# Reordering of the late part of each pipeline step on four engines: x2 split and transposed copies, output projection, hidden, gate and modulation stages, last near groups and Pool adds

A Trainium2 kernel in raw Bass, reviewed for correctness before it was run.

## The reference

~~~python
import numpy as np
import jax
import jax.numpy as jnp
def _softmax(x, axis=-1):
    return jax.nn.softmax(x, axis=axis)
def _gelu(x):
    return jax.nn.gelu(x, approximate=True)
def _silu(x):
    return jax.nn.silu(x)
def _sigmoid(x):
    return jax.nn.sigmoid(x)
def _layernorm(x, axis=-1, eps=1e-05):
    m = jnp.mean(x, axis=axis, keepdims=True)
    v = jnp.var(x, axis=axis, keepdims=True)
    return (x - m) / jnp.sqrt(v + eps)
def _scatter_add(tgt, idx, src, axis=0):
    return tgt.at[idx].add(src)
def _segment_sum(src, seg, n):
    return jax.ops.segment_sum(src, seg, n)
kernel_name = 'mk_cond_resid_d2_seqx_r4_7d1b5f'
def setup_inputs(seed: int=0):
    np.random.seed(seed)
    _w = jnp.asarray
    def _rec_inputs():
        import jax
        import jax.numpy as jnp
        _rk = jax.random.key(seed)
        x = 7.22e-05 + 1 * jax.random.normal(jax.random.fold_in(_rk, 1), (32, 256, 256), jnp.float32)
        _lenS = 256 - jax.random.randint(jax.random.fold_in(_rk, 7), (32,), 0, max(1, 256 // 4) + 1, jnp.int32)
        _lenS2 = 256 - jax.random.randint(jax.random.fold_in(_rk, 8), (32,), 0, max(1, 256 // 4) + 1, jnp.int32)
        fside_BxSxS_0 = 4.13588e-05 + 0.999923 * jax.random.normal(jax.random.fold_in(_rk, 11), (32, 256, 256), jnp.float32)
        itok_B_0_5 = jax.random.randint(jax.random.fold_in(_rk, 12), (32,), 0, 6, jnp.int32)
        condB_tauraws = -5.74692 + 0.777674 * jax.random.normal(jax.random.fold_in(_rk, 13), (32,), jnp.float32)
        cond_256 = -0.000235209 + 0.019331 * jax.random.normal(jax.random.fold_in(_rk, 14), (32, 64), jnp.float32)
        condB_bn2 = jnp.zeros((32,), jnp.float32)
        cond_1024 = -4.10585e-05 + 0.0199478 * jax.random.normal(jax.random.fold_in(_rk, 16), (32, 256), jnp.float32)
        return (x, fside_BxSxS_0, itok_B_0_5, condB_tauraws, cond_256, condB_bn2, cond_1024)
    x, fside_BxSxS_0, itok_B_0_5, condB_tauraws, cond_256, condB_bn2, cond_1024 = _rec_inputs()
    def _L0_cond_setup():
        import jax, jax.numpy as jnp
        import numpy as np
        B, S, D = (8, 256, 256)
        NUM_STAGES = 6
        key = jax.random.key(seed)
        k1, k2, k3, k4, k5 = jax.random.split(key, 5)
        return {'query': jax.random.normal(k1, (B, S, D), dtype=jnp.float32), 'key': jax.random.normal(k2, (B, S, D), dtype=jnp.float32), 'value': jax.random.normal(k3, (B, S, D), dtype=jnp.float32), 'braak_embed': jax.random.normal(k4, (NUM_STAGES, D), dtype=jnp.float32), 'braak_stages': jax.random.randint(k5, (B,), 0, NUM_STAGES, dtype=jnp.int64)}
    _L0_cond_all = _L0_cond_setup()
    _L0_cond_in = {k: v for k, v in _L0_cond_all.items() if k in ('braak_embed',)}
    del _L0_cond_all
    def _L1_cond_setup():
        import jax, jax.numpy as jnp
        import numpy as np
        import math
        B, T, E, D = (4, 512, 256, 4)
        def _tau_init(t):
            a = 0.1 ** (1.0 / max(t - 1, 1))
            tt = -math.log(max(a, 1e-10))
            return math.log(math.exp(tt) - 1 + 1e-10)
        def causal_ema(b, tau_raw):
            alpha = jnp.exp(-jax.nn.softplus(tau_raw)).astype(b.dtype)
            def step(h, bt):
                h = alpha * h + bt
                return (h, h)
            h0 = jnp.zeros((b.shape[0], b.shape[2]), b.dtype)
            _, hs = jax.lax.scan(step, h0, jnp.swapaxes(b, 0, 1))
            return jnp.swapaxes(hs, 0, 1)
        key = jax.random.key(seed)
        ks = jax.random.split(key, 10)
        s = 0.02
        return {'x': jax.random.normal(ks[0], (B, T, E), jnp.float32), 'tau_ctx': jnp.float32(_tau_init(max(T // 2, 4))), 'tau_raws': jnp.array([_tau_init(max(T // 2 ** i, 2)) for i in range(D)], jnp.float32), 'Wg': jax.random.normal(ks[1], (E, 2 * E), jnp.float32) * s, 'bg': jnp.full((E,), -0.5, jnp.float32), 'Wn1': jax.random.normal(ks[2], (E // 4, E), jnp.float32) * s, 'bn1': jnp.zeros((E // 4,), jnp.float32), 'Wn2': jax.random.normal(ks[3], (D, E // 4), jnp.float32) * s, 'bn2': jnp.zeros((D,), jnp.float32), 'blend': jax.random.normal(ks[4], (D, E), jnp.float32) * s, 'Wsoma': jax.random.normal(ks[5], (E, E), jnp.float32) * s, 'bsoma': jnp.zeros((E,), jnp.float32), 'Wtemp': jax.random.normal(ks[6], (E, E), jnp.float32) * s, 'btemp': jnp.zeros((E,), jnp.float32), 'Wout': jax.random.normal(ks[7], (E, E), jnp.float32) * s, 'gamma': jnp.ones((E,), jnp.float32), 'beta': jnp.zeros((E,), jnp.float32)}
    _L1_cond_all = _L1_cond_setup()
    _L1_cond_in = {k: v for k, v in _L1_cond_all.items() if k in ('tau_ctx', 'Wg', 'bg', 'Wn1', 'bn1', 'Wsoma', 'bsoma', 'Wtemp', 'btemp', 'Wout', 'gamma', 'beta')}
    del _L1_cond_all
    return {'x': x, 'fside_BxSxS_0': fside_BxSxS_0, 'itok_B_0_5': itok_B_0_5, 'condB_tauraws': condB_tauraws, 'cond_256': cond_256, 'condB_bn2': condB_bn2, 'cond_1024': cond_1024, 'L0_cond_braak_embed': _L0_cond_in['braak_embed'], 'L1_cond_tau_ctx': _L1_cond_in['tau_ctx'], 'L1_cond_Wg': _L1_cond_in['Wg'], 'L1_cond_bg': _L1_cond_in['bg'], 'L1_cond_Wn1': _L1_cond_in['Wn1'], 'L1_cond_bn1': _L1_cond_in['bn1'], 'L1_cond_Wsoma': _L1_cond_in['Wsoma'], 'L1_cond_bsoma': _L1_cond_in['bsoma'], 'L1_cond_Wtemp': _L1_cond_in['Wtemp'], 'L1_cond_btemp': _L1_cond_in['btemp'], 'L1_cond_Wout': _L1_cond_in['Wout'], 'L1_cond_gamma': _L1_cond_in['gamma'], 'L1_cond_beta': _L1_cond_in['beta']}
def reference(x, fside_BxSxS_0, itok_B_0_5, condB_tauraws, cond_256, condB_bn2, cond_1024, L0_cond_braak_embed, L1_cond_tau_ctx, L1_cond_Wg, L1_cond_bg, L1_cond_Wn1, L1_cond_bn1, L1_cond_Wsoma, L1_cond_bsoma, L1_cond_Wtemp, L1_cond_btemp, L1_cond_Wout, L1_cond_gamma, L1_cond_beta):
    import jax
    import jax.numpy as jnp
    def _L0_cond_ref(query, key, value, braak_embed, braak_stages):
        import jax, jax.numpy as jnp
        import numpy as np
        B, S, D = (8, 256, 256)
        NUM_STAGES = 6
        bias = braak_embed[braak_stages][..., None]
        q = query + bias
        attn = jnp.einsum('bsd,btd->bst', q, key)
        attn = jax.nn.softmax(attn, axis=-1)
        return jnp.einsum('bst,btd->bsd', attn, value)
    def _L1_cond_ref(x, tau_ctx, tau_raws, Wg, bg, Wn1, bn1, Wn2, bn2, blend, Wsoma, bsoma, Wtemp, btemp, Wout, gamma, beta):
        import jax, jax.numpy as jnp
        import numpy as np
        import math
        B, T, E, D = (4, 512, 256, 4)
        def _tau_init(t):
            a = 0.1 ** (1.0 / max(t - 1, 1))
            tt = -math.log(max(a, 1e-10))
            return math.log(math.exp(tt) - 1 + 1e-10)
        def causal_ema(b, tau_raw):
            alpha = jnp.exp(-jax.nn.softplus(tau_raw)).astype(b.dtype)
            def step(h, bt):
                h = alpha * h + bt
                return (h, h)
            h0 = jnp.zeros((b.shape[0], b.shape[2]), b.dtype)
            _, hs = jax.lax.scan(step, h0, jnp.swapaxes(b, 0, 1))
            return jnp.swapaxes(hs, 0, 1)
        ctx = causal_ema(x, tau_ctx)
        gate_in = jnp.concatenate([x, ctx], axis=-1)
        wg = jax.nn.sigmoid(jnp.einsum('btc,ec->bte', gate_in, Wg) + bg)
        gated = x * wg
        h1 = jax.nn.gelu(jnp.einsum('btc,hc->bth', x, Wn1) + bn1, approximate=False)
        mod = 0.5 + jax.nn.sigmoid(jnp.einsum('bth,dh->btd', h1, Wn2) + bn2)
        traces = jax.vmap(lambda tau, m: causal_ema(gated * m[..., None], tau))(tau_raws, jnp.moveaxis(mod, -1, 0))
        blend_w = jax.nn.softmax(blend, axis=0)
        temporal = jnp.einsum('dbtc,dc->btc', traces, blend_w)
        gate = jax.nn.sigmoid(jnp.einsum('btc,ec->bte', temporal, Wtemp) + btemp)
        soma = jax.nn.gelu(jnp.einsum('btc,ec->bte', x, Wsoma) + bsoma, approximate=False)
        out = jnp.einsum('btc,ec->bte', soma * gate, Wout)
        mu = out.mean(-1, keepdims=True)
        var = out.var(-1, keepdims=True)
        return (out - mu) / jnp.sqrt(var + 1e-05) * gamma + beta
    x = x + _L0_cond_ref(x, fside_BxSxS_0, fside_BxSxS_0, L0_cond_braak_embed, itok_B_0_5)
    x = x + _L1_cond_ref(x, L1_cond_tau_ctx, condB_tauraws, L1_cond_Wg, L1_cond_bg, L1_cond_Wn1, L1_cond_bn1, cond_256, condB_bn2, cond_1024, L1_cond_Wsoma, L1_cond_bsoma, L1_cond_Wtemp, L1_cond_btemp, L1_cond_Wout, L1_cond_gamma, L1_cond_beta)
    return x
_drawn_inputs = setup_inputs
def setup_inputs(seed=0):
    import zlib
    import numpy as np
    out = dict(_drawn_inputs(seed))
    spreads = {'condB_bn2': (0.0, 2.0),
     'L1_cond_bg': (-0.5, 0.6),
     'L1_cond_bn1': (0.0, 2.0),
     'L1_cond_bsoma': (0.0, 0.1),
     'L1_cond_btemp': (0.0, 0.508),
     'L1_cond_gamma': (1.0, 0.2),
     'L1_cond_beta': (0.0, 0.1)}
    factors = {'condB_tauraws': 8.0, 'cond_256': 8.0, 'cond_1024': 64.0, 'L1_cond_Wn1': 8.0}
    for name, (base, spread) in spreads.items():
        noise = np.random.default_rng([zlib.crc32(name.encode()), seed]).standard_normal(out[name].shape)
        drawn = base * np.exp(spread * noise) if base else spread * noise
        out[name] = jnp.asarray(drawn.astype(out[name].dtype))
    for name, factor in factors.items():
        out[name] = (out[name] * factor).astype(out[name].dtype)
    return out
~~~

## The kernel before

This version passed the check below.

Parts that the change does not touch are left out, as marked.

~~~python
from contextlib import ExitStack
import concourse.bass as bass
from concourse import mybir
F32 = mybir.dt.float32
F32R = mybir.dt.float32r
I32 = mybir.dt.int32
ALU = mybir.AluOpType
ACT = mybir.ActivationFunctionType
AX_X = mybir.AxisListType.X
P = 128
def build(nc, x_pos, f_pos, x_chn, f_chn, stage, tau, wn2T, bn2, blendT, embed, tau_ctx, wgT, bg, wn1T, bn1, wsT, bs,
          wtT, bt, woT, gamma, beta, out):
    PAIRS, _, NB, ST, D = x_pos.shape
    _, _, CT, _, S = x_chn.shape
    B = PAIRS * NB
    NT = blendT.shape[1]
    NH = wn1T.shape[1]
    NSTAGE = embed.shape[0]
    CH = 16
    REP = P // NT
    KT = S // (REP * CH)
    N = NB * S
    CHN = N // CH
    EPS = 1e-5
    HC = CH // 2
    GROUPS = [(j,) for j in range(HC)] + [(j, j + 1) for j in range(HC, CH, 2)]
    NG = len(GROUPS)
    def width(j):
        return max((CH - j + 1) // 2 * 2, HC)
    NPROD = 4
    NADD = CH - 1
    FAR_AFTER = 9
    bias_d = nc.dram_tensor("bias_rows", (PAIRS, NB, S), F32, kind="Internal").ap()
    with ExitStack() as ctx:
        def sb(name, shape, dt=F32):
            return ctx.enter_context(nc.sbuf_tensor(name, shape, dt))
        def sem(name):
            return ctx.enter_context(nc.semaphore(name))
# ... lines 39 to 41 left out
        Wn1T = sb("Wn1T", [P, CT, P])
        Wn2T = sb("Wn2T", [P, REP, NT])
        WsT = sb("WsT", [P, CT, D])
        WtT = sb("WtT", [P, CT, D])
# ... lines 46 to 50 left out
        btC = sb("btC", [P, CT])
        bn1C = sb("bn1C", [P, 1])
        bn2C = sb("bn2C", [P, 1])
        tauC = sb("tauC", [P, 1])
        alphaC = sb("alphaC", [P, 1])
# ... lines 56 to 76 left out
        Wgh, Wgl = sb("Wgh", [P, CT, D], F32R), sb("Wgl", [P, CT, D], F32R)
        Wn1h, Wn1l = sb("Wn1h", [P, CT, P], F32R), sb("Wn1l", [P, CT, P], F32R)
        Wsh, Wsl = sb("Wsh", [P, CT, D], F32R), sb("Wsl", [P, CT, D], F32R)
        negHalf = sb("negHalf", [P, NB * ST])
# ... lines 81 to 83 left out
        kT = sb("kT", [P, CT, NB, S])
        bias = sb("bias", [P, NB, S])
        qT = sb("qT", [P, CT, NB, S])
        prob = sb("prob", [P, NB, ST, S])
# ... lines 88 to 94 left out
        x2T = sb("x2T", [P, CT, NB, S])
        x2h, x2l = sb("x2h", [P, CT, NB, S], F32R), sb("x2l", [P, CT, NB, S], F32R)
        cxT = sb("cxT", [P, CT, NB, S])
        h1 = sb("h1", [P, N])
        thM = sb("thM", [P, N])
        mN = sb("mN", [P, NB * ST, NT])
        ms = sb("ms", [P, 2, N], F32R)
# ... lines 102 to 121 left out
        wide = prod[:, :, :, :].rearrange("p i t n -> p (i t n)").rearrange("p (j d) -> p j d", d=D)
        assert NPROD * CT * N == CH * D and CH % NPROD == 0
        nearP = [ctx.enter_context(nc.psum_tensor(f"nearP{i}", [P, CT, N], F32)) for i in range(2)]
        work = [ctx.enter_context(nc.psum_tensor(f"work{i}", [P, 2, N], F32)) for i in range(2)]
# ... lines 126 to 150 left out
        x2b_pool = sem("x2b_pool")
        x2T_ps, x2T_sb = sem("x2T_ps"), sem("x2T_sb")
        x2h_sb, x2l_dv = sem("x2h_sb"), sem("x2l_dv")
        cx_dv = sem("cx_dv")
        h1_ps, h1_sb = sem("h1_ps"), sem("h1_sb")
        g_ps, thG_sb, g_dv = sem("g_ps"), sem("thG_sb"), sem("g_dv")
        m_ps, thM_sb, ms_dv = sem("m_ps"), sem("thM_sb"), sem("ms_dv")
        mN_ps, mN_sb = sem("mN_ps"), sem("mN_sb")
        lv_pool = sem("lv_pool")
# ... lines 160 to 170 left out
        NLOAD = 13 + 2 * REP
        NLATE = 2 + REP
        NZERO = 7
# ... lines 174 to 176 left out
        def steps(eng, body):
# ... lines 178 to 181 left out
            with eng.Fori(0, (PAIRS - 4) // 2) as i:
                body(i * 2 + 1, True, True, True, True, 0, i + 1)
                body(i * 2 + 2, True, True, True, True, 1, i + 1)
            for s in range(PAIRS - 3, PAIRS + 1):
                peeled(s)
        block = ctx.enter_context(nc.Block())
        @block.sync
        def _(sp):
            def load_xT(pair):
                sp.dma_start(xT[:, :, :, :], x_chn[pair]).then_inc(xT_in, 16)
            def load_bias(pair):
                sp.dma_start(bias[:, :, :], bias_d[pair].partition_broadcast(P)).then_inc(bias_in, 16)
            def load_kT(pair):
                sp.dma_start(kT[:, :, :, :], f_chn[pair]).then_inc(kT_in, 16)
# ... lines 196 to 214 left out
            for r in range(REP):
                sp.dma_start(tauC[r * NT:(r + 1) * NT, :], tau.rearrange("(n o) -> n o", o=1)).then_inc(w_in, 16)
                sp.dma_start(bn2C[r * NT:(r + 1) * NT, :], bn2.rearrange("(n o) -> n o", o=1)).then_inc(w_in, 16)
            assert len(loads) + 2 * REP == NLOAD
            sp.wait_ge(c_zero, NZERO)
            sp.dma_start(Wn1T[:, :, 0:NH], wn1T.rearrange("(t p) n -> p t n", p=P)).then_inc(w_late, 16)
            sp.dma_start(bn1C[0:NH, :], bn1.rearrange("(n o) -> n o", o=1)).then_inc(w_late, 16)
            for r in range(REP):
                sp.dma_start(Wn2T[0:NH, r, :], wn2T).then_inc(w_late, 16)
            load_kn(0)
            load_xn(0)
# ... lines 226 to 254 left out
        def _(pool):
            pool.memset(ident[:, :], 0.0).then_inc(c_zero, 1)
            pool.memset(zeros[:, :], 0.0).then_inc(c_zero, 1)
            pool.memset(Wn1T[:, :, :], 0.0).then_inc(c_zero, 1)
            pool.memset(Wn2T[:, :, :], 0.0).then_inc(c_zero, 1)
            pool.memset(bn1C[:, :], 0.0).then_inc(c_zero, 1)
            pool.memset(read[:, :, :], 0.0).then_inc(c_zero, 1)
            pool.memset(negHalf[:, :], -0.5).then_inc(c_zero, 1)
# ... lines 263 to 275 left out
            def queries(pair):
# ... lines 277 to 279 left out
                pool.tensor_tensor(qT[:, :, :, :], xT[:, :, :, :],
                                   bias[:, :, :].unsqueeze(1).to_broadcast([P, CT, NB, S]),
                                   ALU.add).then_inc(q_pool, 1)
            queries(0)
            def body(s, n, a, r, z, pa, h):
                pr = 1 - pa
                def add(j):
                    if not r:
                        return
# ... lines 289 to 291 left out
                    elif j > 1:
                        need(pool, near_pool, s * NADD + j - 1)
                    d = acc[:, pr].rearrange("p t (c k) -> p t c k", k=CH)[:, :, :, j:CH]
                    src = prod[:, j % NPROD, :, 0:CHN * (CH - j)].rearrange("p t (c k) -> p t c k", k=CH - j)
                    pool.tensor_tensor(d, d, src, ALU.add).then_inc(near_pool, 1)
                    if j == FAR_AFTER:
                        need(pool, far_sb, (s + 1) * 2)
                        need(pool, near_pool, s * NADD + j)
                        pool.tensor_tensor(acc[:, pr], acc[:, pr], farT[:, :, :], ALU.add)\
                            .then_inc(far_pool, 1)
                for j in range(1, 5):
                    add(j)
                if n:
                    queries(s + 2)
                for j in range(5, 8):
                    add(j)
                if z:
                    tail(s)
                for j in range(8, 10):
                    add(j)
                if a:
                    need(pool, x2_dv, (s + 2) * 4)
                    if z:
                        need(pool, y_dv, s * 4)
                    bb = betaB[:, :].unsqueeze(1).to_broadcast([P, NB * ST, D])
                    pool.tensor_tensor(x2b[:, pa].rearrange("p b t d -> p (b t) d"),
                                       x2n[:, :, :, :].rearrange("p b t d -> p (b t) d"), bb,
                                       ALU.add).then_inc(x2b_pool, 1)
                for j in range(10, 12):
                    add(j)
                if a:
                    need(pool, mN_sb, s + 2)
                    if r:
                        need(pool, st_ps, (s + 1) * 4)
                    each = [P, NB * ST, P // CH, NT]
                    pool.tensor_tensor(lv[:, :, :, :], mN[:, :, :].unsqueeze(2).to_broadcast(each),
                                       leave[:, :, :].unsqueeze(1).to_broadcast(each),
                                       ALU.mult).then_inc(lv_pool, 1)
                for j in range(12, CH):
                    add(j)
            def tail(s):
                need(pool, var_dv, s)
                pool.tensor_tensor(rstd[:, :], varE[:, :], negHalf[:, :], ALU.pow).then_inc(rstd_pool, 1)
            steps(pool, body)
        @block.scalar
        def _(act):
            act.wait_ge(w_in, 16 * NLOAD)
            act.activation(alphaC[:, :], tauC[:, :], ACT.Exp).then_inc(c_exp, 1)
            act.activation(alphaX[:, :], tauX[:, :], ACT.Exp).then_inc(c_exp, 1)
            act.wait_ge(c_blmax, 1)
            for t in range(CT):
                act.activation(blT[:, t, :], blT[:, t, :], ACT.Exp, bias=blM[:, t:t + 1],
                               accum_out=blS[:, t:t + 1]).then_inc(c_blexp, 1)
            act.wait_ge(c_const, 1)
            def body(s, n, a, r, z, pa, h):
                pr = 1 - pa
                def exps(b):
                    need(act, negmax_dv, (s + 1) * 2 + b + 1)
                    if b == 0 and r:
                        need(act, rowinv_dv, s + 1)
                    for t in range(ST):
                        act.activation(prob[:, b, t, :], work[0][:, b, t * S:(t + 1) * S], ACT.Exp,
                                       bias=negmax[:, b, t:t + 1],
                                       accum_out=rowsum[:, b, t:t + 1]).then_inc(prob_sb, 1)
                if a:
                    exps(0)
                if r:
                    for b in range(NB):
                        need(act, gn_ps, s * 2 + b + 1)
                        act.copy(gn[:, b].rearrange("p t d -> p (t d)"), work[1][:, b, :]).then_inc(gn_sb, 1)
                if a:
                    exps(1)
                if z:
                    for t in range(CT):
                        need(act, tg_ps, (s - 1) * 2 + t + 1)
                        act.activation(thT[:, t, :], work[1][:, t, :], ACT.Tanh, bias=btC[:, t:t + 1],
                                       scale=0.5).then_inc(tg_sb, 1)
                if a:
                    for t in range(ST):
                        need(act, pT_ps, (s + 1) * 2 + t + 1)
                        act.copy(probT[:, t].rearrange("p b s -> p (b s)"), work[0][:, t, :]).then_inc(pT_sb, 1)
                if r:
                    for t in range(CT):
                        need(act, far_ps, s * 2 + t + 1)
                        if t == 0:
                            need(act, far_pool, s)
                        act.copy(farT[:, t, :], work[1][:, t, :]).then_inc(far_sb, 1)
                if r:
                    for t in range(CT):
                        need(act, soma_ps, s * 2 + t + 1)
                        act.activation(soma[:, pr, t, :], work[1][:, t, :], ACT.Gelu,
                                       bias=bsC[:, t:t + 1]).then_inc(soma_sb, 1)
                if a:
                    for t in range(CT):
                        need(act, x2T_ps, (s + 1) * 2 + t + 1)
                        act.copy(x2h[:, t].rearrange("p b s -> p (b s)"), work[0][:, t, :]).then_inc(x2h_sb, 1)
                        act.copy(x2T[:, t].rearrange("p b s -> p (b s)"), work[0][:, t, :]).then_inc(x2T_sb, 1)
                if a:
                    need(act, h1_ps, s + 2)
                    act.activation(h1[:, :], work[0][:, 0, :], ACT.Gelu, bias=bn1C[:, 0:1]).then_inc(h1_sb, 1)
                if z:
                    for b in range(NB):
                        need(act, o_ps, (s - 1) * 2 + b + 1)
                        if b == 0:
                            need(act, y_dv, (s - 1) * 4)
                        act.copy(cen[:, b * ST:(b + 1) * ST, :].rearrange("p t d -> p (t d)"),
                                 work[1][:, b, :]).then_inc(o_sb, 1)
                if a:
                    for t in range(CT):
                        need(act, g_ps, (s + 1) * 2 + t + 1)
                        act.activation(thG[:, t, :], work[1][:, t, :], ACT.Tanh, bias=bgC[:, t:t + 1],
                                       scale=0.5).then_inc(thG_sb, 1)
                    need(act, m_ps, s + 2)
                    act.activation(thM[:, :], work[0][:, 0, :], ACT.Tanh, bias=bn2C[:, 0:1],
                                   scale=0.5).then_inc(thM_sb, 1)
                    need(act, mN_ps, s + 2)
                    if r:
                        need(act, lv_pool, s + 1)
                    act.activation(mN[:, :, :], work[0][:, 1, :].rearrange("p (q n) -> p q n", n=P)[:, :, 0:NT],
                                   ACT.Copy, bias=2.0).then_inc(mN_sb, 1)
            steps(act, body)
        @block.tensor
        def _(pe):
            pe.wait_ge(c_ident, 1)
            pe.wait_ge(c_hot, 1)
            pe.matmul(work[0][0:B, 0, 0:S], hot[:, :], emb[:, :], start=True, stop=True).then_inc(c_bias_ps, 1)
            pe.wait_ge(c_w4, 1)
            for t in range(CT):
                ins = pe.transpose(work[1][:, 0, t * P:(t + 1) * P],
                                   w4[:, t].rearrange("p r n -> p (r n)"), ident[:, :])
            ins.then_inc(c_wrep_ps, 1)
            pe.wait_ge(c_chunkend, 1)
            pe.transpose(work[1][:, 1, 0:P], chunkend[:, :], ident[:, :]).then_inc(c_leave_ps, 1)
            pe.wait_ge(c_const, 1)
            def transposes(dst, src_of, done):
                for t in range(2):
                    for i in range(N // P):
                        ins = pe.transpose(dst[:, t, i * P:(i + 1) * P], src_of(t, i), ident[:, :])
                    ins.then_inc(done, 1)
            def project(dst, weights, parts, done, free):
                for e in range(CT):
                    free(e)
                    for k, part in enumerate(parts):
                        ins = pe.matmul(dst[:, e, :], weights[:, k, e * P:(e + 1) * P], part,
                                        start=(k == 0), stop=(k == len(parts) - 1))
                    ins.then_inc(done, 1)
            def thrice(dst, lh, ll, rh, rl, first, last):
                pe.matmul(dst, lh, rh, start=first, stop=False)
                pe.matmul(dst, ll, rh, start=False, stop=False)
                return pe.matmul(dst, lh, rl, start=False, stop=last)
            def flat(v, k):
                return v[:, k].rearrange("p b s -> p (b s)")
            def body(s, n, a, r, z, pa, h):
                pr = 1 - pa
                def near_group(g):
                    if not r:
                        return
# ... lines 449 to 453 left out
                    for t in range(CT):
                        at = 0
                        for j in GROUPS[g]:
                            k = width(j)
                            ins = pe.matmul(p[:, t, at:at + CHN * k], near[:, j, t * P:(t + 1) * P],
                                            ms[:, pr, :].rearrange("p (c k) -> p c k", k=CH)[:, :, 0:k],
                                            start=True, stop=True)
                            at += CHN * k
                    ins.then_inc(near_ps, 1)
                def states(b):
                    dst = work[1]
                    for m in range(KT):
                        st = m // (KT // ST)
                        off = (m % (KT // ST)) * REP
                        ins = pe.matmul(dst[:, m // 2, (m % 2) * D:(m % 2 + 1) * D],
                                        lv[:, b * ST + st, off:off + REP, :].rearrange("p c n -> p (c n)"),
                                        gn[:, b, st, :], start=True, stop=True)
                        if m % 2:
                            ins.then_inc(st_ps, 1)
                if a:
                    need(pe, q_pool, s + 2)
                    need(pe, kT_in, (s + 2) * 16)
                    for b in range(NB):
                        if r:
                            need(pe, mN_sb if b else thM_sb, s + 1)
                        for t in range(ST):
                            for k in range(CT):
# ... lines 481 to 484 left out
                if r:
                    need(pe, g_dv, (s + 1) * 2)
                    for b in range(NB):
# ... lines 488 to 491 left out
                        ins.then_inc(gn_ps, 1)
                near_group(0)
                near_group(1)
                if z:
                    need(pe, near_pool, s * NADD)
                    if not r:
                        need(pe, o_sb, (s - 1) * 2)
                    project(work[1], WtT, [acc[:, pa, k, :] for k in range(CT)], tg_ps,
                            lambda e: r and need(pe, gn_sb, s * 2 + e + 1))
                near_group(2)
                if a:
                    need(pe, prob_sb, (s + 2) * 4)
                    transposes(work[0], lambda t, i: prob[:, i // ST, i % ST, t * P:(t + 1) * P], pT_ps)
                if r:
# ... lines 506 to 509 left out
                    states(0)
                near_group(3)
                if a:
                    need(pe, pT_sb, (s + 2) * 2)
# ... lines 514 to 519 left out
                                                start=(k == 0), stop=(k == ST - 1))
                        ins.then_inc(att_ps, 1)
                if r:
                    need(pe, Hw_dv, s * 4 + 2)
                    states(1)
                near_group(4)
                if r:
                    need(pe, Hw_dv, (s + 1) * 4)
                    for t in range(CT):
                        for b in range(NB):
                            for m in range(KT):
                                ins = pe.matmul(work[1][:, t, b * S:(b + 1) * S],
                                                Hw[:, b, m, t * P:(t + 1) * P], read[:, m, :],
                                                start=(m == 0), stop=(m == KT - 1))
                        ins.then_inc(far_ps, 1)
                        near_group(5 + t)
                if r:
                    for e in range(CT):
                        need(pe, far_sb, s * 2 + e + 1)
                        cols = slice(e * P, (e + 1) * P)
                        for k in range(CT):
                            ins = thrice(work[1][:, e, :], Wsh[:, k, cols], Wsl[:, k, cols], flat(x2h, k),
                                         flat(x2l, k), k == 0, k == CT - 1)
                        ins.then_inc(soma_ps, 1)
                if a:
                    need(pe, x2_dv, (s + 2) * 4)
                    transposes(work[0], lambda t, i: x2n[:, i // ST, i % ST, t * P:(t + 1) * P], x2T_ps)
                near_group(7)
                if a:
                    need(pe, x2T_sb, (s + 2) * 2)
                    need(pe, x2l_dv, (s + 2) * 2)
                    for k in range(CT):
                        ins = thrice(work[0][:, 0, :], Wn1h[:, k, :], Wn1l[:, k, :], flat(x2h, k),
                                     flat(x2l, k), k == 0, k == CT - 1)
                    ins.then_inc(h1_ps, 1)
                if z:
                    need(pe, sg_dv, s * 2)
                    for b in range(NB):
                        if r:
                            need(pe, soma_sb, s * 2 + b + 1)
                        for t in range(ST):
                            for k in range(CT):
                                ins = pe.matmul(work[1][:, b, t * D:(t + 1) * D],
                                                sgT[:, k, b * S + t * P:b * S + (t + 1) * P], WoT[:, k, :],
                                                start=(k == 0), stop=(k == CT - 1))
                        ins.then_inc(o_ps, 1)
                near_group(8)
                if a:
                    if r and not z:
                        need(pe, soma_sb, (s + 1) * 2)
                for e in range(CT):
                    if a:
                        cols = slice(e * P, (e + 1) * P)
                        if z:
                            need(pe, o_sb, (s - 1) * 2 + e + 1)
                        for k in range(CT):
                            thrice(work[1][:, e, :], Wgh[:, k, cols], Wgl[:, k, cols], flat(x2h, k),
                                   flat(x2l, k), k == 0, False)
                        if e == 0:
                            need(pe, cx_dv, (s + 2) * 4)
                        for k in range(CT):
                            ins = pe.matmul(work[1][:, e, :], WgT[:, CT + k, cols], flat(cxT, k),
                                            start=False, stop=(k == CT - 1))
                        ins.then_inc(g_ps, 1)
                    near_group(9 + e)
                if a:
                    need(pe, h1_sb, s + 2)
                    pe.matmul(work[0][:, 0, :], Wn2T[:, :, :].rearrange("p r n -> p (r n)"), h1[:, :],
                              start=True, stop=True).then_inc(m_ps, 1)
                near_group(11)
                if a:
                    need(pe, thM_sb, s + 2)
                    for i in range(N // P):
                        ins = pe.transpose(work[0][:, 1, i * P:(i + 1) * P], thM[:, i * P:(i + 1) * P],
                                           ident[:, :])
                    ins.then_inc(mN_ps, 1)
            steps(pe, body)
        @block.vector
        def _(dve):
            chain = [0]
            def link(ins):
                chain[0] += 1
                ins.then_inc(c_dve, 1)
                dve.wait_ge(c_dve, chain[0])
            dve.wait_ge(w_in, 16 * NLOAD)
            dve.wait_ge(c_row, 1)
            link(dve.tensor_copy(stF[:, :], stI[:, :]))
            link(dve.tensor_copy(rowF[:, :], rowI[:, :]))
            dve.tensor_scalar(hot[:, :], stF[:, :], rowF[:, 0:1], None, ALU.is_equal).then_inc(c_hot, 1)
            link(dve.tensor_reduce(blM[:, :], blT[:, :, :], AX_X, ALU.max))
            dve.tensor_scalar(blM[:, :], blM[:, :], -1.0, None, ALU.mult).then_inc(c_blmax, 1)
            dve.wait_ge(c_exp, 2)
            for a_ in (alphaC, alphaX):
                link(dve.tensor_scalar(a_[:, :], a_[:, :], 1.0, None, ALU.add))
                link(dve.reciprocal(a_[:, :], a_[:, :]))
            dve.wait_ge(c_zero, NZERO)
            dve.tensor_scalar(decayX[:, :], zeros[:, :], alphaX[:, 0:1], None, ALU.add)
            dve.memset(powers[:, 0:1], 1.0)
            link(dve.tensor_tensor_scan(powers[:, 1:S + 1], alphaC[:, 0:1].to_broadcast([P, S]), zeros[:, :],
                                        1.0, ALU.mult, ALU.add))
            ce = chunkend[:, :].rearrange("p (c k) -> p c k", k=CH)
            for k in range(CH):
                ins = dve.tensor_copy(ce[:, :, k], powers[:, CH - 1 - k:CH - k].to_broadcast([P, P // CH]))
            ins.then_inc(c_chunkend, 1)
            dve.wait_ge(c_blexp, CT)
# ... lines 625 to 644 left out
            for r in range(1, REP, 2):
                rows = slice(r * NT, (r + 1) * NT)
                dve.tensor_tensor(near[rows], wide[rows], near[rows].bitcast(F32), ALU.subtract)
            for v in (bgC, btC, bn2C):
                dve.tensor_scalar(v[:, :], v[:, :], 0.5, None, ALU.mult)
            link(dve.tensor_scalar(WoT[:, :, :], WoT[:, :, :], 0.5, None, ALU.mult))
            dve.wait_ge(w_late, 16 * NLATE)
            for w, hi, lo in ((WgT[:, 0:CT, :], Wgh, Wgl), (Wn1T[:, :, :], Wn1h, Wn1l), (WsT[:, :, :], Wsh, Wsl)):
                link(dve.tensor_copy(hi[:, :, :], w))
                ins = dve.tensor_tensor(lo[:, :, :], w, hi[:, :, :].bitcast(F32), ALU.subtract)
# ... lines 655 to 657 left out
            def body(s, n, a, r, z, pa, h):
                def near_group(g):
                    if not r:
                        return
                    need(dve, near_ps, s * NG + g + 1)
                    at = 0
                    for j in GROUPS[g]:
# ... lines 665 to 674 left out
                        at += CHN * n
                def gate(t):
                    need(dve, thG_sb, (s + 1) * 2 + t + 1)
                    if t == 0 and r:
                        need(dve, gn_ps, s * 2)
                    dve.scalar_tensor_tensor(out=gT[:, pa, t, :], in0=thG[:, t, :], scalar=1.0,
                                             in1=x2T[:, t].rearrange("p b s -> p (b s)"),
                                             op0=ALU.add, op1=ALU.mult).then_inc(g_dv, 1)
                def weigh_states(b):
                    for k in range(2):
# ... lines 685 to 689 left out
                if a:
                    for b in range(NB):
# ... lines 692 to 695 left out
                        dve.tensor_scalar(negmax[:, b, :], rowmax[:, b, :], -1.0, None, ALU.mult)\
                           .then_inc(negmax_dv, 1)
                near_group(0)
                near_group(1)
                if z:
                    for t in range(CT):
                        need(dve, tg_sb, (s - 1) * 2 + t + 1)
                        dve.scalar_tensor_tensor(out=sgT[:, t, :], in0=thT[:, t, :], scalar=1.0,
                                                 in1=soma[:, pa, t, :], op0=ALU.add, op1=ALU.mult)\
                           .then_inc(sg_dv, 1)
                near_group(2)
                if r:
                    weigh_states(0)
                if a:
                    need(dve, prob_sb, (s + 2) * 4)
                    dve.reciprocal(rowinv[:, :, :], rowsum[:, :, :]).then_inc(rowinv_dv, 1)
                near_group(3)
                if r:
                    weigh_states(1)
                near_group(4)
                if a:
                    need(dve, rowinv_dv, s + 2)
                    need(dve, x_in, (s + 2) * 16)
                    if r:
                        need(dve, x2b_pool, s + 1)
                    for b in range(NB):
                        need(dve, att_ps, (s + 1) * 2 + b + 1)
                        for t in range(ST):
                            dve.scalar_tensor_tensor(
                                out=x2n[:, b, t, :], in0=work[0][:, b, t * D:(t + 1) * D],
                                scalar=rowinv[:, b, t:t + 1], in1=xn[:, b, t, :],
                                op0=ALU.mult, op1=ALU.add).then_inc(x2_dv, 1)
                near_group(5)
                near_group(6)
                if a:
                    for k in range(CT):
                        need(dve, x2T_sb, (s + 1) * 2 + k + 1)
                        dve.tensor_tensor(x2l[:, k].rearrange("p b s -> p (b s)"), work[0][:, k, :],
                                          x2h[:, k].rearrange("p b s -> p (b s)").bitcast(F32),
                                          ALU.subtract).then_inc(x2l_dv, 1)
                        for b in range(NB):
                            dve.tensor_tensor_scan(cxT[:, k, b, :], decayX[:, :], x2T[:, k, b, :], 0.0,
                                                   ALU.mult, ALU.add).then_inc(cx_dv, 1)
                near_group(7)
                if z:
                    for q in range(NB * ST):
                        b, t = q // ST, q % ST
                        if t == 0:
                            need(dve, o_sb, (s - 1) * 2 + b + 1)
                        dve.bn_stats(stats[:, q, :], cen[:, q, :]).then_inc(st_dv, 1)
                    need(dve, st_dv, s * 4)
                    dve.tensor_tensor(both[:, :, :], stats[:, :, 1:3], stats[:, :, 4:6], ALU.add)\
                       .then_inc(both_dv, 1)
                    dve.tensor_tensor(dif[:, :], stats[:, :, 1], stats[:, :, 4], ALU.subtract)\
                       .then_inc(both_dv, 1)
                    need(dve, both_dv, s * 2)
                    dve.tensor_scalar(mean[:, :], both[:, :, 0], 0.5, None, ALU.mult).then_inc(mean_dv, 1)
                    dve.tensor_tensor(dif2[:, :], dif[:, :], dif[:, :], ALU.mult).then_inc(mean_dv, 1)
                    dve.tensor_scalar(varE[:, :], both[:, :, 1], 1.0 / D, EPS, ALU.mult, ALU.add)\
                       .then_inc(mean_dv, 1)
                    need(dve, mean_dv, s * 3)
                    dve.scalar_tensor_tensor(out=varE[:, :], in0=dif2[:, :], scalar=0.25, in1=varE[:, :],
                                             op0=ALU.mult, op1=ALU.add).then_inc(var_dv, 1)
                    for q in range(NB * ST):
                        dve.scalar_tensor_tensor(
                            out=cen[:, q, :], in0=cen[:, q, :], scalar=mean[:, q:q + 1],
                            in1=gammaB[:, :], op0=ALU.subtract, op1=ALU.mult).then_inc(cen_dv, 1)
                near_group(8)
                near_group(9)
                if a:
                    gate(0)
                if z:
                    need(dve, rstd_pool, s)
                    need(dve, x2b_pool, s)
                    need(dve, cen_dv, s * 4)
                    need(dve, y_out[pa], h * 16)
                    for q in range(NB * ST):
                        dve.scalar_tensor_tensor(
                            out=y[:, pa, q // ST, q % ST, :], in0=cen[:, q, :], scalar=rstd[:, q:q + 1],
                            in1=x2b[:, pa, q // ST, q % ST, :], op0=ALU.mult, op1=ALU.add).then_inc(y_dv, 1)
                near_group(10)
                if a:
                    gate(1)
                near_group(11)
                if a:
                    need(dve, thM_sb, s + 2)
                    dve.tensor_scalar(ms[:, pa, :], thM[:, :], 2.0, None, ALU.add).then_inc(ms_dv, 1)
                    need(dve, ms_dv, (s + 1) * 2 + 1)
                    up = slice(P // 2, P)
                    dve.scalar_tensor_tensor(out=ms[up, pa, :], in0=thM[up, :], scalar=2.0,
                                             in1=ms[up, pa, :].bitcast(F32), op0=ALU.add, op1=ALU.subtract)\
                       .then_inc(ms_dv, 1)
            steps(dve, body)
def kernel(x, fside_BxSxS_0, itok_B_0_5, condB_tauraws, cond_256, condB_bn2, cond_1024, L0_cond_braak_embed,
           L1_cond_tau_ctx, L1_cond_Wg, L1_cond_bg, L1_cond_Wn1, L1_cond_bn1, L1_cond_Wsoma, L1_cond_bsoma,
           L1_cond_Wtemp, L1_cond_btemp, L1_cond_Wout, L1_cond_gamma, L1_cond_beta):
    import numpy as np
    import concourse.bacc as bacc
    from concourse.bass_utils import run_bass_kernel_spmd
    def by_partition(v):
        return np.asarray(v).reshape(-1, P).T
    B, S, D = x.shape
    NB = 2
    def by_position(v):
        return np.asarray(v).reshape(B // NB, NB, S // P, P, D).transpose(0, 3, 1, 2, 4)
    def by_channel(v):
        return np.asarray(v).reshape(B // NB, NB, S, D // P, P).transpose(0, 4, 3, 1, 2)
    arrays = {
        "x_pos": by_position(x), "f_pos": by_position(fside_BxSxS_0),
        "x_chn": by_channel(x), "f_chn": by_channel(fside_BxSxS_0), "stage": itok_B_0_5, "tau": condB_tauraws,
        "wn2T": np.asarray(cond_256).T, "bn2": condB_bn2, "blendT": np.asarray(cond_1024).T,
        "embed": L0_cond_braak_embed, "tau_ctx": np.asarray(L1_cond_tau_ctx).reshape(1),
        "wgT": np.asarray(L1_cond_Wg).T, "bg": by_partition(L1_cond_bg), "wn1T": np.asarray(L1_cond_Wn1).T,
        "bn1": L1_cond_bn1, "wsT": np.asarray(L1_cond_Wsoma).T, "bs": by_partition(L1_cond_bsoma),
        "wtT": np.asarray(L1_cond_Wtemp).T, "bt": by_partition(L1_cond_btemp), "woT": np.asarray(L1_cond_Wout).T,
        "gamma": L1_cond_gamma, "beta": L1_cond_beta,
    }
    arrays = {"in_" + k: np.ascontiguousarray(v) for k, v in arrays.items()}
    nc = bacc.Bacc("TRN2", target_bir_lowering=False, num_devices=1)
    args = [nc.dram_tensor(k, v.shape, mybir.dt.from_np(v.dtype), kind="ExternalInput").ap()
            for k, v in arrays.items()]
    out = nc.dram_tensor("out", arrays["in_x_pos"].shape, F32, kind="ExternalOutput").ap()
# ... lines 818 to 821 left out
~~~

## The change

The change shortens the critical path through the second half of each step. The Vector engine may form the low part `x2l` as soon as the high part `x2h` exists, while the Scalar engine goes on to copy `x2T`. The output projection is issued ahead of the hidden layer, and the modulation matmul and its tanh go between the two gate halves. The `mN` transposes and `ms` now come before the last near groups, and Pool finishes its adds before it builds `lv`.

~~~diff
--- before.py
+++ after.py
@@ -316,9 +316,9 @@
                     bb = betaB[:, :].unsqueeze(1).to_broadcast([P, NB * ST, D])
                     pool.tensor_tensor(x2b[:, pa].rearrange("p b t d -> p (b t) d"),
                                        x2n[:, :, :, :].rearrange("p b t d -> p (b t) d"), bb,
                                        ALU.add).then_inc(x2b_pool, 1)
-                for j in range(10, 12):
+                for j in range(10, CH):
                     add(j)
                 if a:
                     need(pool, mN_sb, s + 2)
                     if r:
@@ -326,10 +326,8 @@
                     each = [P, NB * ST, P // CH, NT]
                     pool.tensor_tensor(lv[:, :, :, :], mN[:, :, :].unsqueeze(2).to_broadcast(each),
                                        leave[:, :, :].unsqueeze(1).to_broadcast(each),
                                        ALU.mult).then_inc(lv_pool, 1)
-                for j in range(12, CH):
-                    add(j)
             def tail(s):
                 need(pool, var_dv, s)
                 pool.tensor_tensor(rstd[:, :], varE[:, :], negHalf[:, :], ALU.pow).then_inc(rstd_pool, 1)
             steps(pool, body)
@@ -384,27 +382,29 @@
                 if a:
                     for t in range(CT):
                         need(act, x2T_ps, (s + 1) * 2 + t + 1)
                         act.copy(x2h[:, t].rearrange("p b s -> p (b s)"), work[0][:, t, :]).then_inc(x2h_sb, 1)
+                    for t in range(CT):
                         act.copy(x2T[:, t].rearrange("p b s -> p (b s)"), work[0][:, t, :]).then_inc(x2T_sb, 1)
-                if a:
-                    need(act, h1_ps, s + 2)
-                    act.activation(h1[:, :], work[0][:, 0, :], ACT.Gelu, bias=bn1C[:, 0:1]).then_inc(h1_sb, 1)
                 if z:
                     for b in range(NB):
                         need(act, o_ps, (s - 1) * 2 + b + 1)
                         if b == 0:
                             need(act, y_dv, (s - 1) * 4)
                         act.copy(cen[:, b * ST:(b + 1) * ST, :].rearrange("p t d -> p (t d)"),
                                  work[1][:, b, :]).then_inc(o_sb, 1)
                 if a:
+                    need(act, h1_ps, s + 2)
+                    act.activation(h1[:, :], work[0][:, 0, :], ACT.Gelu, bias=bn1C[:, 0:1]).then_inc(h1_sb, 1)
+                if a:
                     for t in range(CT):
                         need(act, g_ps, (s + 1) * 2 + t + 1)
                         act.activation(thG[:, t, :], work[1][:, t, :], ACT.Tanh, bias=bgC[:, t:t + 1],
                                        scale=0.5).then_inc(thG_sb, 1)
-                    need(act, m_ps, s + 2)
-                    act.activation(thM[:, :], work[0][:, 0, :], ACT.Tanh, bias=bn2C[:, 0:1],
-                                   scale=0.5).then_inc(thM_sb, 1)
+                        if t == 0:
+                            need(act, m_ps, s + 2)
+                            act.activation(thM[:, :], work[0][:, 0, :], ACT.Tanh, bias=bn2C[:, 0:1],
+                                           scale=0.5).then_inc(thM_sb, 1)
                     need(act, mN_ps, s + 2)
                     if r:
                         need(act, lv_pool, s + 1)
                     act.activation(mN[:, :, :], work[0][:, 1, :].rearrange("p (q n) -> p q n", n=P)[:, :, 0:NT],
@@ -544,15 +544,8 @@
                 if a:
                     need(pe, x2_dv, (s + 2) * 4)
                     transposes(work[0], lambda t, i: x2n[:, i // ST, i % ST, t * P:(t + 1) * P], x2T_ps)
                 near_group(7)
-                if a:
-                    need(pe, x2T_sb, (s + 2) * 2)
-                    need(pe, x2l_dv, (s + 2) * 2)
-                    for k in range(CT):
-                        ins = thrice(work[0][:, 0, :], Wn1h[:, k, :], Wn1l[:, k, :], flat(x2h, k),
-                                     flat(x2l, k), k == 0, k == CT - 1)
-                    ins.then_inc(h1_ps, 1)
                 if z:
                     need(pe, sg_dv, s * 2)
                     for b in range(NB):
                         if r:
@@ -562,8 +555,15 @@
                                 ins = pe.matmul(work[1][:, b, t * D:(t + 1) * D],
                                                 sgT[:, k, b * S + t * P:b * S + (t + 1) * P], WoT[:, k, :],
                                                 start=(k == 0), stop=(k == CT - 1))
                         ins.then_inc(o_ps, 1)
+                if a:
+                    need(pe, x2T_sb, (s + 2) * 2)
+                    need(pe, x2l_dv, (s + 2) * 2)
+                    for k in range(CT):
+                        ins = thrice(work[0][:, 0, :], Wn1h[:, k, :], Wn1l[:, k, :], flat(x2h, k),
+                                     flat(x2l, k), k == 0, k == CT - 1)
+                    ins.then_inc(h1_ps, 1)
                 near_group(8)
                 if a:
                     if r and not z:
                         need(pe, soma_sb, (s + 1) * 2)
@@ -580,20 +580,22 @@
                         for k in range(CT):
                             ins = pe.matmul(work[1][:, e, :], WgT[:, CT + k, cols], flat(cxT, k),
                                             start=False, stop=(k == CT - 1))
                         ins.then_inc(g_ps, 1)
-                    near_group(9 + e)
-                if a:
-                    need(pe, h1_sb, s + 2)
-                    pe.matmul(work[0][:, 0, :], Wn2T[:, :, :].rearrange("p r n -> p (r n)"), h1[:, :],
-                              start=True, stop=True).then_inc(m_ps, 1)
-                near_group(11)
+                    if e == 0:
+                        near_group(9)
+                    if a and e == 0:
+                        need(pe, h1_sb, s + 2)
+                        pe.matmul(work[0][:, 0, :], Wn2T[:, :, :].rearrange("p r n -> p (r n)"), h1[:, :],
+                                  start=True, stop=True).then_inc(m_ps, 1)
                 if a:
                     need(pe, thM_sb, s + 2)
                     for i in range(N // P):
                         ins = pe.transpose(work[0][:, 1, i * P:(i + 1) * P], thM[:, i * P:(i + 1) * P],
                                            ident[:, :])
                     ins.then_inc(mN_ps, 1)
+                near_group(10)
+                near_group(11)
             steps(pe, body)
         @block.vector
         def _(dve):
             chain = [0]
@@ -728,12 +730,14 @@
                 near_group(5)
                 near_group(6)
                 if a:
                     for k in range(CT):
-                        need(dve, x2T_sb, (s + 1) * 2 + k + 1)
+                        need(dve, x2h_sb, (s + 1) * 2 + k + 1)
                         dve.tensor_tensor(x2l[:, k].rearrange("p b s -> p (b s)"), work[0][:, k, :],
                                           x2h[:, k].rearrange("p b s -> p (b s)").bitcast(F32),
                                           ALU.subtract).then_inc(x2l_dv, 1)
+                    for k in range(CT):
+                        need(dve, x2T_sb, (s + 1) * 2 + k + 1)
                         for b in range(NB):
                             dve.tensor_tensor_scan(cxT[:, k, b, :], decayX[:, :], x2T[:, k, b, :], 0.0,
                                                    ALU.mult, ALU.add).then_inc(cx_dv, 1)
                 near_group(7)
@@ -772,20 +776,20 @@
                     for q in range(NB * ST):
                         dve.scalar_tensor_tensor(
                             out=y[:, pa, q // ST, q % ST, :], in0=cen[:, q, :], scalar=rstd[:, q:q + 1],
                             in1=x2b[:, pa, q // ST, q % ST, :], op0=ALU.mult, op1=ALU.add).then_inc(y_dv, 1)
-                near_group(10)
-                if a:
-                    gate(1)
-                near_group(11)
                 if a:
                     need(dve, thM_sb, s + 2)
                     dve.tensor_scalar(ms[:, pa, :], thM[:, :], 2.0, None, ALU.add).then_inc(ms_dv, 1)
                     need(dve, ms_dv, (s + 1) * 2 + 1)
                     up = slice(P // 2, P)
                     dve.scalar_tensor_tensor(out=ms[up, pa, :], in0=thM[up, :], scalar=2.0,
                                              in1=ms[up, pa, :].bitcast(F32), op0=ALU.add, op1=ALU.subtract)\
                        .then_inc(ms_dv, 1)
+                near_group(10)
+                if a:
+                    gate(1)
+                near_group(11)
             steps(dve, body)
 def kernel(x, fside_BxSxS_0, itok_B_0_5, condB_tauraws, cond_256, condB_bn2, cond_1024, L0_cond_braak_embed,
            L1_cond_tau_ctx, L1_cond_Wg, L1_cond_bg, L1_cond_Wn1, L1_cond_bn1, L1_cond_Wsoma, L1_cond_bsoma,
            L1_cond_Wtemp, L1_cond_btemp, L1_cond_Wout, L1_cond_gamma, L1_cond_beta):
~~~

## The check

The check is the build for the chip, then a run in the instruction-level simulator with its race detector on. The run must end, and the outputs must be finite and agree with the reference within bounds. The ways it can end:

A. it passes
B. a data race: two accesses to the same memory (SBUF, PSUM or DRAM) that nothing orders, a PSUM bank conflict among them
C. a semaphore race: a wait that different increments can meet, or an increment or clear that is not ordered with a wait and can change what the wait sees
D. deadlock or hang: instructions wait on each other for ever, whether the build finds the cycle, the simulator stops, or the run times out
E. NaN or inf turns up in an output or on the way
F. wrong values: finite, but they differ from the reference by more than the check allows
G. a read of memory that was never written or still holds another tile's data, or an access out of bounds
H. the build refuses the kernel: no space, an operand or instruction that the hardware rules do not allow, or a check of the builder such as low-precision accumulation
I. the chip stops the program with an error

## The review, before the run

With NB = 2 and S = 256, N is 512, so each `work[i][:, t, :]` is exactly one 2 KiB PSUM bank. The two `nearP` and two `work` tensors fill all eight banks. Ordering therefore has to hold per bank.

**x2h / x2T / x2l on `work[0]` (least trusted).**
- Before, the Scalar engine copied `x2h[t]` and `x2T[t]` back to back. The Vector engine waited `x2T_sb >= (s+1)*2+k+1`, so both Scalar reads of bank k had finished before `x2l[k]` read it.
- Now the Scalar order is x2h0, x2h1, x2T0, x2T1, and the Vector engine waits only `need(dve, x2h_sb, (s + 1) * 2 + k + 1)`.
- The count is right: `x2h_sb` rises by two per `a` step, from one engine. It covers the SBUF operand `x2h`.
- Nothing orders the `x2l` read of `work[0][:, k, :]` against `act.copy(x2T..., work[0][:, t, :])`. Both cover all 128 partitions of one bank.
- Using the cycle table in the Trainium skill, "VectorE: DVE Perf Modes", a Scalar PSUM copy takes about (172+512)/1.2 = 570 ns. A Vector PSUM read takes about (120+512)/0.96 = 658 ns.
- Taking the end of x2h0 as zero, x2l0 holds bank 0 over 0–658, and x2T0 reads bank 0 over 570–1140. x2l1 holds bank 1 over 658–1316, and x2T1 reads it over 1140–1710. Both banks overlap, in every `a` step from s = -1.
- The data stay intact, since both sides read. The Trainium skill, "PSUM — Partial Sum Buffer", says that two engines on one bank and quadrant collide, reads against reads included.
- The remaining doubt is whether the race detector flags two reads.

**Other `work[0]` uses: safe.**
- h1 overwrites bank 0 after `x2T_sb` and `x2l_dv` both reach (s+2)*2.
- The modulation matmul waits `h1_sb`. The `mN` transposes into bank 1 wait `thM_sb`.
- The next scores wait `thM_sb` for bank 0 and `mN_sb` for bank 1.

**`work[1]`: safe.**
- The output projection waits `soma_sb` per bank. Gate half e waits `o_sb` per bank.
- The next `gn` waits `g_dv`, which implies both `thG` reads are done.
- `thG0` reads bank 0 while the e = 1 matmuls write bank 1.

**Deadlock: none found.**
- Tensor now issues o, h1, near 8, g0, near 9, m, g1, mN, near 10, near 11. Scalar takes o, h1, thG0, thM, thG1, mN in the same order.
- Vector waits for `thM_sb` before near 10. The modulation matmul needs only near 9, `h1_sb` and g0, none of which depends on near 10.
- Pool's adds 10–15 need Vector near 9, 10 and 11. With four product slots, near 11 reuses the slots of adds 10 and 11. Those adds follow `x2b`, whose `y_dv` wait is met before near 10.
- `lv` waits for `mN_sb`, and `mN` waits for `mN_ps` and for the previous step's `lv_pool`. No cycle forms.

**Peeled steps: safe.** With `a` false, near 9 is still issued at e = 0, then 10 and 11, so `near_ps` keeps 12 increments per step. With `z` false and `r` true, the `soma_sb` guard before the gate remains.

**SBUF reuse: safe.**
- `ms[:, pa]` is written while near 10 and 11 read `ms[:, pr]`. Its old readers finished with the previous step's `near_ps`.
- `thM` is rewritten only after `mN_ps` and a later `negmax_dv`, which follows the `ms` reads.
- `h1` is rewritten after `m_ps`.
- `x2h` and `x2l` are rewritten after `x2T_ps`, which follows soma's reads on Tensor.

**Numerics and operands.** Every expression, shape and dtype is unchanged. `x2l` still subtracts from an intact PSUM tile, with one PSUM input and one SBUF input. No new unwritten read appears.

A 30%, B 63%, C 2%, D 2%, E 0.5%, F 1%, G 0.5%, H 0.5%, I 0.5%.

Forecast: B.

## The result

The version failed with a data race.

~~~text
PsumBankConflict: PSUM bank conflict (core 0): DVE READ(work0) and the earlier Activation READ(work0) both use PSUM bank 4, partitions 0-31, and nothing orders them: the earlier instruction is Activation instruction #13 and engine DVE is only synchronized with Activation instructions through #11. Two engines may not access one 2048-byte PSUM bank within the same 32-partition quadrant at the same time, reads included and whether or not their bytes overlap (here partitions 0-127 on Activation and 0-127 on DVE): the bank is one single-ported RAM per partition and the hardware does not arbitrate. On trn2 the NEFF runs to completion and NRT reports TRAINIUM_NC_ERROR_TYPE_PSUM_COLLISION (NRT_EXEC_COMPLETED_WITH_ERR, code 1004), a colliding read can return corrupted data and a colliding Activation or DVE write is mostly dropped; measured for every pairing of a PE write, an Activation read or write and a DVE read or write in one block, clean across quadrants and across banks. Order the two with a semaphore wait, or put them on different banks. (neuron-cc's scheduler fences such pairs, in a pass concourse does not run; Tile serializes the accesses to each PSUM bank.)
Prior Instruction I-754 : ACT TensorCopy out=[dt.float32@x2T_set:[[1024, 128], [1, 512]]] in=[dt.float32@work0_set:[[1024, 128], [1, 512]]]  update:S[x2T_sb]++1
Current Instruction I-2455 : DVE TensorTensor wait:S[x2h_sb]>=1 out=[dt.float32r@x2l_set:[[1024, 128], [1, 512]]] in=[dt.float32@work0_set:[[1024, 128], [1, 512]], dt.float32@x2h_set:[[1024, 128], [1, 512]]] op=AluOpType.subtract  update:S[x2l_dv]++1
~~~

## The repair

A later version passed the same check. Against the failing version:

~~~diff
--- before.py
+++ after.py
@@ -144,19 +144,19 @@
         score_ps = sem("score_ps")
         max_dv, negmax_dv = sem("max_dv"), sem("negmax_dv")
         prob_sb = sem("prob_sb")
         rowinv_dv = sem("rowinv_dv")
         pT_ps, pT_sb = sem("pT_ps"), sem("pT_sb")
         att_ps = sem("att_ps")
         x2_dv = sem("x2_dv")
         x2b_pool = sem("x2b_pool")
         x2T_ps, x2T_sb = sem("x2T_ps"), sem("x2T_sb")
-        x2h_sb, x2l_dv = sem("x2h_sb"), sem("x2l_dv")
+        x2l_dv = sem("x2l_dv")
         cx_dv = sem("cx_dv")
         h1_ps, h1_sb = sem("h1_ps"), sem("h1_sb")
         g_ps, thG_sb, g_dv = sem("g_ps"), sem("thG_sb"), sem("g_dv")
         m_ps, thM_sb, ms_dv = sem("m_ps"), sem("thM_sb"), sem("ms_dv")
         mN_ps, mN_sb = sem("mN_ps"), sem("mN_sb")
         lv_pool = sem("lv_pool")
         gn_ps, gn_sb = sem("gn_ps"), sem("gn_sb")
         st_ps, Hw_dv = sem("st_ps"), sem("Hw_dv")
         far_ps, far_sb = sem("far_ps"), sem("far_sb")
@@ -376,20 +376,19 @@
                         act.copy(farT[:, t, :], work[1][:, t, :]).then_inc(far_sb, 1)
                 if r:
                     for t in range(CT):
                         need(act, soma_ps, s * 2 + t + 1)
                         act.activation(soma[:, pr, t, :], work[1][:, t, :], ACT.Gelu,
                                        bias=bsC[:, t:t + 1]).then_inc(soma_sb, 1)
                 if a:
                     for t in range(CT):
                         need(act, x2T_ps, (s + 1) * 2 + t + 1)
-                        act.copy(x2h[:, t].rearrange("p b s -> p (b s)"), work[0][:, t, :]).then_inc(x2h_sb, 1)
-                    for t in range(CT):
+                        act.copy(x2h[:, t].rearrange("p b s -> p (b s)"), work[0][:, t, :])
                         act.copy(x2T[:, t].rearrange("p b s -> p (b s)"), work[0][:, t, :]).then_inc(x2T_sb, 1)
                 if z:
                     for b in range(NB):
                         need(act, o_ps, (s - 1) * 2 + b + 1)
                         if b == 0:
                             need(act, y_dv, (s - 1) * 4)
                         act.copy(cen[:, b * ST:(b + 1) * ST, :].rearrange("p t d -> p (t d)"),
                                  work[1][:, b, :]).then_inc(o_sb, 1)
                 if a:
@@ -725,24 +724,22 @@
                         for t in range(ST):
                             dve.scalar_tensor_tensor(
                                 out=x2n[:, b, t, :], in0=work[0][:, b, t * D:(t + 1) * D],
                                 scalar=rowinv[:, b, t:t + 1], in1=xn[:, b, t, :],
                                 op0=ALU.mult, op1=ALU.add).then_inc(x2_dv, 1)
                 near_group(5)
                 near_group(6)
                 if a:
                     for k in range(CT):
-                        need(dve, x2h_sb, (s + 1) * 2 + k + 1)
-                        dve.tensor_tensor(x2l[:, k].rearrange("p b s -> p (b s)"), work[0][:, k, :],
-                                          x2h[:, k].rearrange("p b s -> p (b s)").bitcast(F32),
+                        need(dve, x2T_sb, (s + 1) * 2 + k + 1)
+                        dve.tensor_tensor(x2l[:, k, :, :], x2T[:, k, :, :], x2h[:, k, :, :].bitcast(F32),
                                           ALU.subtract).then_inc(x2l_dv, 1)
                     for k in range(CT):
-                        need(dve, x2T_sb, (s + 1) * 2 + k + 1)
                         for b in range(NB):
                             dve.tensor_tensor_scan(cxT[:, k, b, :], decayX[:, :], x2T[:, k, b, :], 0.0,
                                                    ALU.mult, ALU.add).then_inc(cx_dv, 1)
                 near_group(7)
                 if z:
                     for q in range(NB * ST):
                         b, t = q // ST, q % ST
                         if t == 0:
                             need(dve, o_sb, (s - 1) * 2 + b + 1)
~~~

## Which parts matter

Each of these was run through the same check:

- only the part of the repair at lines 385 to 386 (from `act.copy(x2h[:, t].rearrange("p b s -> p (b s)"), work[0][:, t, :]).th`) of the failing version: deadlocked ("DeadlockException: Deadlock detected! / simulate(): machine quiescent with 59 timeline(s) still parked — deadlock: /   core 0 I-101: parked on SemWait { wait: SyncWait { sync_type: semaphore, id: 128, ant_name: Some("score_ps"), wait_mode: sem_ge_imm, wait_value: Some(4), wait_reg: None }, receive_overhead_ns: 0 }")
- only the part of the repair at lines 734 to 739 (from `need(dve, x2h_sb, (s + 1) * 2 + k + 1)`) of the failing version: passed the check

## Why

**The fault.** The Scalar engine now copies both halves of `x2h` before either half of `x2T`. The second loop holds `act.copy(x2T[:, t].rearrange("p b s -> p (b s)"), work[0][:, t, :]).then_inc(x2T_sb, 1)`. The Vector engine forms `x2l` after only `need(dve, x2h_sb, (s + 1) * 2 + k + 1)`, and it reads `work[0][:, k, :]`. `x2h_sb` tells it that the `x2h` copy of bank k is done. It says nothing about the `x2T` copy, which reads the same bank later in Scalar order.

**The message, counted out.** The wait printed is `S[x2h_sb]>=1`. From `(s + 1) * 2 + k + 1` that is s = -1, k = 0. Scalar instructions up to there, counted from 1 with `r` and `z` false in that step, are:
- four in the set-up (two `alpha` exponentials, two blend exponentials);
- two in `exps(0)` and two in `exps(1)`;
- two `probT` copies;
- `x2h` t = 0 as #11, `x2h` t = 1 as #12, `x2T` t = 0 as #13.

This fits the message, in which DVE is synchronized only through #11 and the conflicting read is #13, a copy into `x2T`. The two `nearP` tensors take banks 0 to 3, so `work[0][:, 0, :]` is bank 4, as printed. The pair at k = 1 is unordered in the same way. The run stopped at the first pair.

In the passing version the wait on `x2T_sb` did two jobs. It covered the SBUF operands `x2h` and `x2T`, and it also kept the `x2l` read of the bank behind both Scalar reads. Replacing it with a wait on the operand `x2h` alone dropped the second job.

**The repair.** The run of parts decides. Lines 734 to 739 alone passed. There the Vector engine waits for `x2T_sb` and subtracts `x2h` from `x2T` in SBUF, so it no longer touches `work[0]` at this point. Scalar runs in order, so `x2T_sb` at that count also covers the `x2h` copy of the same k. The wait inside the scan loop becomes redundant, since the first loop has already met it for both k. Tensor still waits for `x2T_sb` and `x2l_dv` before the hidden layer overwrites bank 4. This is a cure: the PSUM read is gone and a true wait orders the SBUF reads.

The Scalar part, lines 385 to 386, is not needed. Applied alone it deadlocked. In Scalar's code the copy to `x2h` comes first and there loses its increment. In Vector's code the waiter comes after `near_group(6)` and still asks for `x2h_sb` at 1 or more, so no line can ever release it. Tensor then stops further down its own step at `need(pe, x2l_dv, (s + 2) * 2)`, before the next step's scores. The printed wait on `score_ps` for 4 fits that, but the lines that raise and await it are left out. Removing the semaphore's declaration is tidying.

The other moves of the change stand in the passing version unaltered: output projection first, `m` between the gate halves, `mN` and `ms` before the last near groups, Pool's adds before `lv`. They have nothing to do with the failure.

**Not settled.** The repair changes both the wait and the operand. Going back to the `x2T_sb` wait while still reading `work[0]` should order both Scalar reads of the bank before the Vector read (not run). Reading `x2T` behind the `x2h_sb` wait would leave an unordered SBUF read (not run).

## On a chip

Yes, whenever the two reads overlap in time: the Trainium skill, "PSUM — Partial Sum Buffer", reports that a ScalarE read and a VectorE read on one bank and quadrant raise `PSUM_COLLISION` with status 1004 and mostly return wrong data, near the edge of the overlap even without the error. Here that could corrupt `x2l` or `x2T`. How often they overlap in this kernel was not measured.

## The review in hindsight

The forecast was right. The deciding step was "Nothing orders the `x2l` read of `work[0][:, k, :]` against `act.copy(x2T..., work[0][:, t, :])`". It came from asking what else reads the bank, after finding that `x2h_sb` covers the SBUF operand `x2h`. The step, the pair of reads and the lack of any order between them all match the message.

There is one real flaw. "The data stay intact, since both sides read" contradicts the very page cited in the next sentence, which reports that colliding reads mostly return wrong data. The same assumption returns under numerics as "an intact PSUM tile".

The remaining doubt about two reads was also larger than it had to be. The rule quoted there includes reads, and the check's list names a PSUM bank conflict.

## What to carry to other kernels

When a wait is weakened so that one engine starts earlier, list every access of the other engines to the same PSUM bank, not only the producer of the operand. Two reads of one bank by the Scalar and Vector engines need an order as much as a read and a write do. A semaphore raised after the first of two reads of a bank says nothing about the second, whether the two stand in one loop or in two. If an exact, unrounded SBUF copy of the bank exists, reading that copy behind its own semaphore takes this read off the bank; later writes of the bank and of the copy still need their own waits.
